# A change to a kernel

A Trainium2 kernel in raw Bass. Each change is traced through the code before it is run; then its result is given, and at the end why.

## The inputs

From the reference program:

~~~python
kernel_name = 'mk_conv_preact_d1_conv_nhwc384_r2_3da043'
_drawn_inputs = setup_inputs
def setup_inputs(seed: int=0):
    np.random.seed(seed)
    _w = jnp.asarray
    def _rec_inputs():
        import jax
        import jax.numpy as jnp
        _gk = jax.random.key(seed)
        x = 0.0001064 + 1 * jax.random.normal(jax.random.fold_in(_gk, 1), (2, 128, 128, 192), jnp.float32)
        return x
    x = _rec_inputs()
    def _L0_conv_setup():
        import jax, jax.numpy as jnp
        import numpy as np
        WINDOW = (1, 5, 20)
        FILL = 1.0
        def box_sum(x, axis, w):
            if w == 1:
                return x
            lo = w // 2
            hi = w - lo - 1
            xm = jnp.moveaxis(x, axis, -1)
            shp = xm.shape
            xr = xm.reshape(-1, 1, shp[-1])
            k = jnp.ones((1, 1, w), x.dtype)
            y = jax.lax.conv_general_dilated(xr, k, window_strides=(1,), padding=[(lo, hi)])
            return jnp.moveaxis(y.reshape(shp), -1, axis)
        key = jax.random.key(seed)
        x = jax.random.normal(key, (2, 128, 128, 192), dtype=jnp.float32)
        return {'x': x}
    _L0_conv_all = _L0_conv_setup()
    _L0_conv_in = {k: v for k, v in _L0_conv_all.items() if k in ()}
    del _L0_conv_all
    return {'x': x}
def setup_inputs(seed=0):
    import zlib
    import numpy as np
    out = dict(_drawn_inputs(seed))
    spreads = {}
    factors = {}
    for name, (base, spread) in spreads.items():
        noise = np.random.default_rng([zlib.crc32(name.encode()), seed]).standard_normal(out[name].shape)
        drawn = base * np.exp(spread * noise) if base else spread * noise
        out[name] = jnp.asarray(drawn.astype(out[name].dtype))
    for name, factor in factors.items():
        out[name] = (out[name] * factor).astype(out[name].dtype)
    return out
~~~

## The kernel

This version passes the check below.

~~~python
from contextlib import ExitStack
import concourse.bass as bass
from concourse import mybir
F32 = mybir.dt.float32
ALU = mybir.AluOpType
ACT = mybir.ActivationFunctionType
AX = mybir.AxisListType
BATCH, ROWS, W, C = 2, 128, 128, 192
GROUPS = 32
GC = C // GROUPS
W_WIN, C_WIN = 5, 20
W_LO = W_WIN // 2
C_LO = C_WIN // 2
C_HI = C_WIN - C_LO - 1
EPS = 1e-5
TINY = 1e-26
CA = 128
CB = C - CA
NA = CA + C_LO
B0 = CA - C_HI - 1
NB = C - B0
PAIR = 2
STEP = 8
PPS = STEP // PAIR
STEPS = ROWS // STEP
TOTAL = BATCH * STEPS
PCOLS = PAIR * C
TILES = PCOLS // 128
QUAD = 2
SLOTS = 24
HOME = (8, 0)
CHUNK = 32
CHUNKS = ROWS // CHUNK
SPC = CHUNK // STEP
STATS_STEPS = 3
SHARES = ((0, 11), (11, 22), (22, 32))
COEF_STEP = CHUNKS * STATS_STEPS
HALF_COUNT = CHUNK * GC // 2
TRIPLES = 2 * CHUNKS
def static(v):
    return isinstance(v, int)
def wait_count(eng, sem, count):
    if not static(count) or count > 0:
        eng.wait_ge(sem, count)
def window_ratio_kernel(nc, x, out):
    ctx = ExitStack()
    with ctx:
        sb = lambda name, shape: ctx.enter_context(nc.sbuf_tensor(name, shape, F32))
        ps = lambda name: ctx.enter_context(nc.psum_tensor(name, [128, 512], F32))
        sem = lambda name: ctx.enter_context(nc.semaphore(name))
        xs = sb("xs", [128, SLOTS * STEP, C])
        xc = [sb(f"xc{i}", [128, PPS, PCOLS]) for i in range(2)]
        xc2 = [sb(f"xc2_{i}", [128, PPS, PCOLS]) for i in range(2)]
        s2 = [sb(f"s2_{i}", [128, PCOLS]) for i in range(2)]
        u = [sb(f"u_{i}", [128, PCOLS]) for i in range(2)]
        r0 = [sb(f"r0_{i}", [128, PCOLS]) for i in range(2)]
        q = [sb(f"q_{i}", [128, PCOLS]) for i in range(2)]
        t1 = sb("t1", [128, PPS, PCOLS])
        t2 = sb("t2", [128, PPS, PCOLS])
        b5 = sb("b5", [128, W])
        b5d = sb("b5d", [128, W])
        b20a = sb("b20a", [128, NA])
        b20b = sb("b20b", [128, PAIR, NB])
        b20a_r = [sb(f"b20a_r{b}", [128, NA]) for b in range(BATCH)]
        b20b_r = [sb(f"b20b_r{b}", [128, PAIR, NB]) for b in range(BATCH)]
        mean_c = [sb(f"mean_c{b}", [128, C]) for b in range(BATCH)]
        averager = sb("averager", [128, 128])
        tiny_bias = sb("tiny_bias", [128, 1])
        triples = sb("triples", [128, GROUPS, TRIPLES, 3])
        dev = sb("dev", [128, GROUPS, TRIPLES])
        mean_sum = sb("mean_sum", [128, GROUPS])
        dev_sum = sb("dev_sum", [128, GROUPS])
        m2_sum = sb("m2_sum", [128, GROUPS])
        ssq_c = sb("ssq_c", [128, CA + 2 * CB])
        inv_var = sb("inv_var", [128, 2])
        S = [ps("S0"), ps("S1")]
        U = [ps("U0"), ps("U1")]
        D = [ps("D0"), ps("D1")]
        N = [ps("N0"), ps("N1")]
        mean_ps = D[0][:, PCOLS:PCOLS + GROUPS]
        var_ps = D[1][:, PCOLS:PCOLS + 2]
        loaded = [[sem(f"loaded{b}_{j}") for j in range(CHUNKS)] for b in range(BATCH)]
        consts_ready = sem("consts_ready")
        pool_own = sem("pool_own")
        dve_own = sem("dve_own")
        mean_sum_ready = sem("mean_sum_ready")
        mean_in_psum = sem("mean_in_psum")
        ssq_ready = sem("ssq_ready")
        var_in_psum = sem("var_in_psum")
        mean_ready = sem("mean_ready")
        b20_ready = sem("b20_ready")
        xc_ready = sem("xc_ready")
        xc2_ready = sem("xc2_ready")
        s_ready = sem("s_ready")
        u_ready = sem("u_ready")
        s2_ready = sem("s2_ready")
        us_ready = sem("us_ready")
        d_ready = sem("d_ready")
        n_ready = sem("n_ready")
        r0_ready = sem("r0_ready")
        q_ready = sem("q_ready")
        t1_ready = sem("t1_ready")
        t2_ready = sem("t2_ready")
        ratio_ready = sem("ratio_ready")
        out_ready = sem("out_ready")
        stored = [sem("stored0"), sem("stored1")]
        block = ctx.enter_context(nc.Block())
        def x_rows(step, b, first=0, count=STEP):
            at = (step - b * STEPS + HOME[b]) * STEP + first
            return xs[:, bass.ds(at, count), :]
        def dram_rows(t, b, step, count):
            return t[b, bass.ds((step - b * STEPS) * STEP, count * STEP), :, :].rearrange("h w c -> w h c")
        def load_second_half(sp, t):
            sp.wait_ge(stored[t % 2], 16 * (t // 2 + 1))
            at = (HOME[0] + t) * STEP
            sp.dma_start(xs[:, at:at + STEP, :], dram_rows(x, 1, STEPS + STEPS // 2 + t, 1))\
              .then_inc(loaded[1][CHUNKS // 2 + t // SPC], 16)
        @block.sync
        def _(sp):
            for j in range(CHUNKS):
                sp.dma_start(xs[:, (HOME[0] + j * SPC) * STEP:(HOME[0] + (j + 1) * SPC) * STEP, :],
                             dram_rows(x, 0, j * SPC, SPC)).then_inc(loaded[0][j], 16)
            for j in range(CHUNKS // 2):
                sp.dma_start(xs[:, (HOME[1] + j * SPC) * STEP:(HOME[1] + (j + 1) * SPC) * STEP, :],
                             dram_rows(x, 1, STEPS + j * SPC, SPC)).then_inc(loaded[1][j], 16)
            def store(t, b, parity):
                sp.wait_ge(out_ready, (PPS // QUAD) * (t + 1))
                sp.dma_start(dram_rows(out, b, t, 1), x_rows(t, b)).then_inc(stored[parity], 16)
            reused = STEPS // 2
            for t in range(reused):
                store(t, 0, t % 2)
                if t:
                    load_second_half(sp, t - 1)
            store(reused, 0, 0)
            load_second_half(sp, reused - 1)
            store(reused + 1, 0, 1)
            with sp.Fori(reused // 2 + 1, STEPS // 2) as i:
                store(2 * i, 0, 0)
                store(2 * i + 1, 0, 1)
            with sp.Fori(STEPS // 2, STEPS) as i:
                store(2 * i, 1, 0)
                store(2 * i + 1, 1, 1)
            for parity in range(2):
                sp.wait_ge(stored[parity], 16 * TOTAL // 2)
        def wait_loaded(eng, b, chunk):
            eng.wait_ge(loaded[b][chunk], 16 * SPC if b and chunk >= CHUNKS // 2 else 16)
        @block.gpsimd
        def _(pool):
            own = [0]
            def band(ap, conditions):
                nc.gpsimd.memset(ap, 1.0).then_inc(pool_own, 1)
                own[0] += 1
                for base, channel, pattern in conditions:
                    pool.wait_ge(pool_own, own[0])
                    nc.gpsimd.affine_select(out=ap, in_=ap, compare_op=ALU.is_ge, fill=0.0, base=base,
                                            pattern=pattern, channel_multiplier=channel)\
                      .then_inc(pool_own, 1)
                    own[0] += 1
            band(b5[:, :], [(W_LO, -1, [[1, W]]), (W_LO, 1, [[-1, W]])])
            band(b20a[:, :], [(C_HI, -1, [[1, NA]]), (C_LO, 1, [[-1, NA]])])
            band(b20b[:, :, :], [
                (B0 - CA + C_HI, -1, [[CB, PAIR], [1, NB]]), (CA - B0 + C_LO, 1, [[-CB, PAIR], [-1, NB]]),
                (0, 1, [[-CB, PAIR], [0, NB]]), (CB - 1, -1, [[CB, PAIR], [0, NB]])])
            pool.wait_ge(pool_own, own[0])
            nc.gpsimd.memset(averager[:, :], 1.0 / (TRIPLES * 128)).then_inc(consts_ready, 1)
            def centre(t, b, buf):
                wait_count(pool, s_ready, PPS * (t - 1))
                wait_count(pool, xc2_ready, t - 1)
                rows = x_rows(t, b).rearrange("p (n r) c -> p n r c", r=PAIR)
                for c0, c1 in ((0, CA), (CA, C)):
                    to = xc[buf][:, :, PAIR * c0:PAIR * c1].rearrange("p n (r c) -> p n r c", r=PAIR)
                    mean = mean_c[b][:, c0:c1].unsqueeze(1).unsqueeze(1).to_broadcast([128, PPS, PAIR, c1 - c0])
                    last = nc.gpsimd.tensor_tensor(to, rows[:, :, :, c0:c1], mean, ALU.subtract)
                last.then_inc(xc_ready, 1)
            for b in range(BATCH):
                for j in range(CHUNKS):
                    wait_loaded(pool, b, j)
                pool.wait_ge(mean_ready, b + 1)
                if b == 0:
                    centre(0, b, 0)
                    centre(1, b, 1)
                with pool.Fori(b * STEPS // 2 + (b == 0), (b + 1) * STEPS // 2) as i:
                    centre(2 * i, b, 0)
                    centre(2 * i + 1, b, 1)
        @block.scalar
        def _(act):
            def square_xc(t, buf):
                act.wait_ge(xc_ready, t + 1)
                wait_count(act, u_ready, PPS * (t - 1))
                nc.scalar.activation(xc2[buf][:, :, :], xc[buf][:, :, :], ACT.Square).then_inc(xc2_ready, 1)
            def first_stage(n, k):
                act.wait_ge(s_ready, n + 1)
                wait_count(act, n_ready, n - 1)
                nc.scalar.activation(s2[k % 2][:, :], S[k % 2][:, 0:PCOLS], ACT.Square).then_inc(s2_ready, 1)
                act.wait_ge(u_ready, n + 1)
                wait_count(act, d_ready, n - 1)
                nc.scalar.activation(u[k % 2][:, :], U[k % 2][:, 0:PCOLS], ACT.Copy).then_inc(us_ready, 1)
            def invert(n, k):
                act.wait_ge(d_ready, n + 1)
                wait_count(act, q_ready, n - 1)
                nc.scalar.activation(r0[k % 2][:, :], D[k % 2][:, 0:PCOLS], ACT.Abs_reciprocal_sqrt,
                                     bias=tiny_bias[:, 0:1]).then_inc(r0_ready, 1)
                act.wait_ge(r0_ready, n + 1)
                wait_count(act, t2_ready, n - 1)
                nc.scalar.activation(q[k % 2][:, :], r0[k % 2][:, :], ACT.Square).then_inc(q_ready, 1)
            def two_steps(i, last=False):
                for k in range(2 * PPS):
                    n = 2 * PPS * i + k
                    if not (last and k == 2 * PPS - 1):
                        first_stage(n + 1, k + 1)
                    invert(n, k)
                    if k % PPS == 1 and not (last and k > PPS):
                        square_xc(2 * i + k // PPS + 1, (k // PPS + 1) % 2)
            act.wait_ge(consts_ready, 2)
            square_xc(0, 0)
            first_stage(0, 0)
            two_steps(0)
            with act.Fori(1, TOTAL // 2 - 1) as i:
                two_steps(i)
            two_steps(TOTAL // 2 - 1, last=True)
        @block.tensor
        def _(pe):
            def first_stage(n, t, k):
                pair, buf = k % PPS, (k // PPS) % 2
                tiles = lambda a: [a[buf][:, pair, 128 * j:128 * (j + 1)] for j in range(TILES)]
                if k % PPS == 0:
                    pe.wait_ge(xc_ready, t + 1)
                wait_count(pe, s2_ready, n - 1)
                for j, tile in enumerate(tiles(xc)):
                    mm = nc.tensor.matmul(S[k % 2][:, 128 * j:128 * (j + 1)], tile, b5[:, :], start=True, stop=True)
                mm.then_inc(s_ready, 1)
                if k % PPS == 0:
                    pe.wait_ge(xc2_ready, t + 1)
                wait_count(pe, us_ready, n - 1)
                for j, tile in enumerate(tiles(xc2)):
                    mm = nc.tensor.matmul(U[k % 2][:, 128 * j:128 * (j + 1)], tile, b5d[:, :], start=True, stop=True)
                mm.then_inc(u_ready, 1)
            def box20(bank, data, b):
                o = bank[:, 0:PCOLS].rearrange("p (r c) -> p r c", r=PAIR)
                nc.tensor.matmul(o[:, 0, 0:NA], data[:, 0:128], b20a_r[b][:, :], start=True, stop=False,
                                 skip_group_check=True)
                nc.tensor.matmul(o[:, 1, 0:NA], data[:, 128:256], b20a_r[b][:, :], start=False, stop=False,
                                 skip_group_check=True)
                return nc.tensor.matmul(o[:, :, B0:C], data[:, 256:384], b20b_r[b][:, :, :], start=False, stop=True,
                                        skip_group_check=True)
            def second_stage(n, k, b, extra=None):
                pe.wait_ge(us_ready, n + 1)
                wait_count(pe, t1_ready, n - 1)
                mm = box20(D[k % 2], u[k % 2], b)
                if extra is not None:
                    mm = extra()
                mm.then_inc(d_ready, 1)
                pe.wait_ge(s2_ready, n + 1)
                wait_count(pe, t2_ready, n - 1)
                box20(N[k % 2], s2[k % 2], b).then_inc(n_ready, 1)
            def average_means(b):
                pe.wait_ge(mean_sum_ready, b + 1)
                return nc.tensor.matmul(mean_ps, averager[:, :], mean_sum[:, :], start=True, stop=True)
            def average_squares(b):
                pe.wait_ge(ssq_ready, b + 1)
                nc.tensor.matmul(var_ps[:, 0:1], ssq_c[:, 0:CA], averager[:, 0:1], start=True, stop=True)
                return nc.tensor.matmul(var_ps[:, 1:2], ssq_c[:, CA:CA + 2 * CB], averager[:, 0:1],
                                        start=True, stop=True)
            def two_steps(i, b, last=False, extras=None):
                for k in range(2 * PPS):
                    n = 2 * PPS * i + k
                    if not (last and k == 2 * PPS - 1):
                        first_stage(n + 1, 2 * i + (k + 1) // PPS, k + 1)
                    second_stage(n, k, b, (extras or {}).get(k))
            pe.wait_ge(consts_ready, 2)
            average_means(0).then_inc(mean_in_psum, 1)
            average_squares(0).then_inc(var_in_psum, 1)
            first_stage(0, 0, 0)
            pe.wait_ge(b20_ready, 1)
            two_steps(0, 0)
            with pe.Fori(1, COEF_STEP // 2) as i:
                two_steps(i, 0)
            two_steps(COEF_STEP // 2, 0, extras={0: lambda: average_means(1), 7: lambda: average_squares(1)})
            two_steps(COEF_STEP // 2 + 1, 0)
            pe.wait_ge(b20_ready, 2)
            with pe.Fori(STEPS // 2, TOTAL // 2 - 1) as i:
                two_steps(i, 1)
            two_steps(TOTAL // 2 - 1, 1, last=True)
        @block.vector
        def _(dve):
            own = [0]
            def link(ins):
                own[0] += 1
                ins.then_inc(dve_own, 1)
                dve.wait_ge(dve_own, own[0])
            def measure(b, chunk, g0, g1):
                for g in range(g0, g1):
                    rows = xs[:, bass.ds((HOME[b] + SPC * chunk) * STEP, CHUNK), g * GC:(g + 1) * GC]
                    to = triples[:, g, bass.ds(2 * chunk, 2), :].rearrange("p a b -> p (a b)")
                    last = nc.vector.bn_stats(to, rows)
                return last
            def sum_means():
                nc.vector.tensor_reduce(mean_sum[:, :], triples[:, :, :, 1], AX.X, ALU.add).then_inc(mean_sum_ready, 1)
            def spread_mean(b):
                mean_g = mean_ps.unsqueeze(2)
                nc.vector.tensor_copy(mean_c[b][:, :].rearrange("p (g c) -> p g c", g=GROUPS),
                                      mean_g.to_broadcast([128, GROUPS, GC])).then_inc(mean_ready, 1)
                link(nc.vector.tensor_tensor(dev[:, :, :], triples[:, :, :, 1],
                                             mean_g.to_broadcast([128, GROUPS, TRIPLES]), ALU.subtract))
            def sum_squares():
                link(nc.vector.tensor_tensor(dev[:, :, :], dev[:, :, :], dev[:, :, :], ALU.mult))
                link(nc.vector.tensor_reduce(dev_sum[:, :], dev[:, :, :], AX.X, ALU.add))
                link(nc.vector.tensor_reduce(m2_sum[:, :], triples[:, :, :, 2], AX.X, ALU.add))
                link(nc.vector.scalar_tensor_tensor(m2_sum[:, :], dev_sum[:, :], float(HALF_COUNT), m2_sum[:, :],
                                                    ALU.mult, ALU.add))
                link(nc.vector.tensor_copy(ssq_c[:, 0:C].rearrange("p (g c) -> p g c", g=GROUPS),
                                           m2_sum[:, :].unsqueeze(2).to_broadcast([128, GROUPS, GC])))
                nc.vector.tensor_copy(ssq_c[:, C:C + CB], ssq_c[:, CA:C]).then_inc(ssq_ready, 1)
            def fold_variance(b):
                link(nc.vector.tensor_scalar(inv_var[:, :], var_ps, 1.0 / HALF_COUNT, EPS, ALU.mult, ALU.add))
                link(nc.vector.reciprocal(inv_var[:, :], inv_var[:, :]))
                nc.vector.tensor_scalar(b20a_r[b][:, :], b20a[:, :], inv_var[:, 0:1], None, ALU.mult)
                nc.vector.tensor_scalar(b20b_r[b][:, :, :], b20b[:, :, :], inv_var[:, 1:2], None, ALU.mult)\
                  .then_inc(b20_ready, 1)
            def quotient(n, k):
                dve.wait_ge(q_ready, n + 1)
                nc.vector.scalar_tensor_tensor(t1[:, k, :], D[k % 2][:, 0:PCOLS], -TINY, q[k % 2][:, :],
                                               ALU.add, ALU.mult).then_inc(t1_ready, 1)
                dve.wait_ge(n_ready, n + 1)
                nc.vector.scalar_tensor_tensor(t2[:, k, :], N[k % 2][:, 0:PCOLS], TINY, q[k % 2][:, :],
                                               ALU.add, ALU.mult).then_inc(t2_ready, 1)
            def finish(t, n, k, b):
                f = lambda a: a[:, k - QUAD + 1:k + 1, :].rearrange("p a b -> p (a b)")
                rows = x_rows(t, b, PAIR * (k - QUAD + 1), PAIR * QUAD).rearrange("p a b -> p (a b)")
                dve.wait_ge(t2_ready, n + 1)
                nc.vector.scalar_tensor_tensor(f(t1), f(t1), 2.0, f(t2), ALU.add, ALU.mult)\
                  .then_inc(ratio_ready, 1)
                dve.wait_ge(ratio_ready, (PPS // QUAD) * t + k // QUAD + 1)
                nc.vector.scalar_tensor_tensor(rows, f(t1), 1.0, rows, ALU.min, ALU.add).then_inc(out_ready, 1)
            def step(t, b, before=None):
                for k in range(PPS):
                    n = PPS * t + k
                    if before and k in before:
                        before[k]()
                    quotient(n, k)
                    if k % QUAD == QUAD - 1:
                        finish(t, n, k, b)
            nc.vector.memset(tiny_bias[:, :], -TINY)
            dve.wait_ge(consts_ready, 1)
            link(nc.vector.tensor_scalar(b5d[:, :], b5[:, :], -float(W_WIN), None, ALU.mult))
            for e in range(W_LO):
                for w in (e, W - 1 - e):
                    last = nc.vector.tensor_scalar(b5d[:, w:w + 1], b5[:, w:w + 1], -float(W_LO + 1 + e), None,
                                                   ALU.mult)
            last.then_inc(consts_ready, 1)
            for j in range(CHUNKS):
                wait_loaded(dve, 0, j)
                last = measure(0, j, 0, GROUPS)
            link(last)
            sum_means()
            dve.wait_ge(mean_in_psum, 1)
            spread_mean(0)
            sum_squares()
            dve.wait_ge(var_in_psum, 1)
            fold_variance(0)
            for j in range(CHUNKS):
                wait_loaded(dve, 1, j)
                for s, (g0, g1) in enumerate(SHARES):
                    step(STATS_STEPS * j + s, 0)
                    last = measure(1, j, g0, g1)
            link(last)
            sum_means()
            def take_mean():
                dve.wait_ge(q_ready, PPS * COEF_STEP + 1)
                spread_mean(1)
            step(COEF_STEP, 0, before={0: take_mean})
            sum_squares()
            def take_variance():
                dve.wait_ge(q_ready, PPS * (COEF_STEP + 2))
                fold_variance(1)
            step(COEF_STEP + 1, 0, before={PPS - 1: take_variance})
            with dve.Fori(COEF_STEP + 2, STEPS) as t:
                step(t, 0)
            with dve.Fori(STEPS, TOTAL) as t:
                step(t, 1)
def kernel(x):
    import numpy as np
    import concourse.bacc as bacc
    from concourse.bass_utils import run_bass_kernel_spmd
    nc = bacc.Bacc("TRN2", target_bir_lowering=False, num_devices=1)
    x = np.ascontiguousarray(x)
    x_dram = nc.dram_tensor("x", x.shape, F32, kind="ExternalInput").ap()
    out_dram = nc.dram_tensor("out", x.shape, F32, kind="ExternalOutput").ap()
    window_ratio_kernel(nc, x_dram, out_dram)
    r = run_bass_kernel_spmd(nc, [{"x": x}], core_ids=[0])
    return r.results[0]["out"]
~~~

## The check

Each version is built for the chip and then run in the instruction-level simulator with its race detector on. The run must end, and the outputs must be finite and agree with the reference within bounds. A version can fail by a data race, a semaphore race, a deadlock, NaN or inf, wrong values, a read of memory that it has not written, or a refusal by the build. The simulator fills memory that was never written with NaN and refuses most reads of bytes that still belong to an earlier tile. The race detector takes semaphore waits and drains, with what follows from them, as order. Queue order serves between TensorE's matmuls and transposes, except in the row-tile case below; on another engine it does not order a compute instruction's write after an earlier compute instruction's read, whatever the distance. It also counts as data races, when nothing orders them, two engines on one PSUM bank and 32-partition quadrant, reads included; two matmuls from different row tiles of one tiling mode into one bank and quadrant; and two Pool instructions in which different Q7 cores both read or both write the same 16 partitions, the cores being counted from each operand's start partition. A wait on an engine's compute instruction covers its earlier compute instructions. Most reads of SBUF or PSUM bytes last written under another tensor's name are refused, padding included.

## Change 1, to the kernel above

~~~diff
--- before.py
+++ after.py
@@ -32,11 +32,15 @@
 CHUNK = 32
 CHUNKS = ROWS // CHUNK
 SPC = CHUNK // STEP
-STATS_STEPS = 3
-SHARES = ((0, 11), (11, 22), (22, 32))
-COEF_STEP = CHUNKS * STATS_STEPS
+STATS_FROM = 5
+STATS_STEPS = 2
+COEF_STEP = STEPS - 2
+MEAN_PAIR, VAR_PAIR = 0, 5
 HALF_COUNT = CHUNK * GC // 2
 TRIPLES = 2 * CHUNKS
+RAW = STEPS // 2
+LOADS = 8
+LOAD_STEPS = STEPS // LOADS
 def static(v):
     return isinstance(v, int)
 def wait_count(eng, sem, count):
@@ -65,6 +69,9 @@
         b20b_r = [sb(f"b20b_r{b}", [128, PAIR, NB]) for b in range(BATCH)]
         mean_c = [sb(f"mean_c{b}", [128, C]) for b in range(BATCH)]
         averager = sb("averager", [128, 128])
+        c1_row = sb("c1_row", [128, W])
+        c1_mean = sb("c1_mean", [128, PCOLS])
+        mean_tiles = sb("mean_tiles", [128, CA + 2 * CB])
         tiny_bias = sb("tiny_bias", [128, 1])
         triples = sb("triples", [128, GROUPS, TRIPLES, 3])
         dev = sb("dev", [128, GROUPS, TRIPLES])
@@ -79,7 +86,15 @@
         N = [ps("N0"), ps("N1")]
         mean_ps = D[0][:, PCOLS:PCOLS + GROUPS]
         var_ps = D[1][:, PCOLS:PCOLS + 2]
-        loaded = [[sem(f"loaded{b}_{j}") for j in range(CHUNKS)] for b in range(BATCH)]
+        mean_tiles_ps = D[1][:, PCOLS + 2:PCOLS + 4]
+        loaded0 = [sem(f"loaded0_{j}") for j in range(LOADS)]
+        loaded1 = [sem(f"loaded1_{j}") for j in range(CHUNKS)]
+        raw_copied = sem("raw_copied")
+        raw_kept = sem("raw_kept")
+        mean_tiles_ready = sem("mean_tiles_ready")
+        mean_tiles_in_psum = sem("mean_tiles_in_psum")
+        c1_mean_ready = sem("c1_mean_ready")
+        raw_centred = sem("raw_centred")
         consts_ready = sem("consts_ready")
         pool_own = sem("pool_own")
         dve_own = sem("dve_own")
@@ -99,6 +114,7 @@
         n_ready = sem("n_ready")
         r0_ready = sem("r0_ready")
         q_ready = sem("q_ready")
+        measured = sem("measured")
         t1_ready = sem("t1_ready")
         t2_ready = sem("t2_ready")
         ratio_ready = sem("ratio_ready")
@@ -110,31 +126,41 @@
             return xs[:, bass.ds(at, count), :]
         def dram_rows(t, b, step, count):
             return t[b, bass.ds((step - b * STEPS) * STEP, count * STEP), :, :].rearrange("h w c -> w h c")
-        def load_second_half(sp, t):
-            sp.wait_ge(stored[t % 2], 16 * (t // 2 + 1))
-            at = (HOME[0] + t) * STEP
-            sp.dma_start(xs[:, at:at + STEP, :], dram_rows(x, 1, STEPS + STEPS // 2 + t, 1))\
-              .then_inc(loaded[1][CHUNKS // 2 + t // SPC], 16)
+        def tiles_of(rows, c0, c1):
+            return rows.rearrange("p (n r) c -> p n r c", r=PAIR)[:, :, :, c0:c1]
+        def raw_box(n, count=1):
+            flat = xs[:, 0:RAW * STEP, :].rearrange("p r c -> p (r c)")
+            return flat[:, bass.ds(n * PCOLS, count * PCOLS)]
+        def centre(eng, ops, t, b, buf):
+            wait_count(eng, s_ready, PPS * (t - 1))
+            wait_count(eng, xc2_ready, t - 1)
+            for c0, c1 in ((0, CA), (CA, C)):
+                to = xc[buf][:, :, PAIR * c0:PAIR * c1].rearrange("p n (r c) -> p n r c", r=PAIR)
+                mean = mean_c[b][:, c0:c1].unsqueeze(1).unsqueeze(1).to_broadcast([128, PPS, PAIR, c1 - c0])
+                last = ops.tensor_tensor(to, tiles_of(x_rows(t, b), c0, c1), mean, ALU.subtract)
+            last.then_inc(xc_ready, 1)
         @block.sync
         def _(sp):
-            for j in range(CHUNKS):
-                sp.dma_start(xs[:, (HOME[0] + j * SPC) * STEP:(HOME[0] + (j + 1) * SPC) * STEP, :],
-                             dram_rows(x, 0, j * SPC, SPC)).then_inc(loaded[0][j], 16)
-            for j in range(CHUNKS // 2):
-                sp.dma_start(xs[:, (HOME[1] + j * SPC) * STEP:(HOME[1] + (j + 1) * SPC) * STEP, :],
-                             dram_rows(x, 1, STEPS + j * SPC, SPC)).then_inc(loaded[1][j], 16)
+            for j in range(LOADS):
+                at = (HOME[0] + j * LOAD_STEPS) * STEP
+                sp.dma_start(xs[:, at:at + LOAD_STEPS * STEP, :],
+                             dram_rows(x, 0, j * LOAD_STEPS, LOAD_STEPS)).then_inc(loaded0[j], 16)
             def store(t, b, parity):
                 sp.wait_ge(out_ready, (PPS // QUAD) * (t + 1))
                 sp.dma_start(dram_rows(out, b, t, 1), x_rows(t, b)).then_inc(stored[parity], 16)
-            reused = STEPS // 2
-            for t in range(reused):
+            def load1(t):
+                at = (HOME[1] + t) * STEP
+                sp.dma_start(xs[:, at:at + STEP, :], dram_rows(x, 1, STEPS + t, 1)).then_inc(loaded1[t // SPC], 16)
+            for t in range(RAW + 1):
                 store(t, 0, t % 2)
+                if t < RAW:
+                    sp.wait_ge(s2_ready, PPS * (t + 1))
+                    load1(t)
                 if t:
-                    load_second_half(sp, t - 1)
-            store(reused, 0, 0)
-            load_second_half(sp, reused - 1)
-            store(reused + 1, 0, 1)
-            with sp.Fori(reused // 2 + 1, STEPS // 2) as i:
+                    sp.wait_ge(stored[(t - 1) % 2], 16 * ((t - 1) // 2 + 1))
+                    load1(RAW + t - 1)
+            store(RAW + 1, 0, 1)
+            with sp.Fori(RAW // 2 + 1, STEPS // 2) as i:
                 store(2 * i, 0, 0)
                 store(2 * i + 1, 0, 1)
             with sp.Fori(STEPS // 2, STEPS) as i:
@@ -142,8 +168,8 @@
                 store(2 * i + 1, 1, 1)
             for parity in range(2):
                 sp.wait_ge(stored[parity], 16 * TOTAL // 2)
-        def wait_loaded(eng, b, chunk):
-            eng.wait_ge(loaded[b][chunk], 16 * SPC if b and chunk >= CHUNKS // 2 else 16)
+        def wait_loaded1(eng, chunk):
+            eng.wait_ge(loaded1[chunk], 16 * SPC)
         @block.gpsimd
         def _(pool):
             own = [0]
@@ -163,78 +189,119 @@
                 (0, 1, [[-CB, PAIR], [0, NB]]), (CB - 1, -1, [[CB, PAIR], [0, NB]])])
             pool.wait_ge(pool_own, own[0])
             nc.gpsimd.memset(averager[:, :], 1.0 / (TRIPLES * 128)).then_inc(consts_ready, 1)
-            def centre(t, b, buf):
+            def copy_raw(t, buf):
                 wait_count(pool, s_ready, PPS * (t - 1))
-                wait_count(pool, xc2_ready, t - 1)
-                rows = x_rows(t, b).rearrange("p (n r) c -> p n r c", r=PAIR)
                 for c0, c1 in ((0, CA), (CA, C)):
                     to = xc[buf][:, :, PAIR * c0:PAIR * c1].rearrange("p n (r c) -> p n r c", r=PAIR)
-                    mean = mean_c[b][:, c0:c1].unsqueeze(1).unsqueeze(1).to_broadcast([128, PPS, PAIR, c1 - c0])
-                    last = nc.gpsimd.tensor_tensor(to, rows[:, :, :, c0:c1], mean, ALU.subtract)
-                last.then_inc(xc_ready, 1)
-            for b in range(BATCH):
-                for j in range(CHUNKS):
-                    wait_loaded(pool, b, j)
-                pool.wait_ge(mean_ready, b + 1)
-                if b == 0:
-                    centre(0, b, 0)
-                    centre(1, b, 1)
-                with pool.Fori(b * STEPS // 2 + (b == 0), (b + 1) * STEPS // 2) as i:
-                    centre(2 * i, b, 0)
-                    centre(2 * i + 1, b, 1)
+                    last = nc.gpsimd.tensor_copy(to, tiles_of(x_rows(t, 0), c0, c1))
+                last.then_inc(raw_copied, 1)
+            def centre_raw(t):
+                box = raw_box(PPS * t, PPS).rearrange("p (n w) -> p n w", n=PPS)
+                nc.gpsimd.tensor_tensor(box, box, c1_mean[:, :].unsqueeze(1).to_broadcast([128, PPS, PCOLS]),
+                                        ALU.subtract).then_inc(raw_centred, 1)
+            for t in range(RAW):
+                if t % LOAD_STEPS == 0:
+                    pool.wait_ge(loaded0[t // LOAD_STEPS], 16)
+                copy_raw(t, t % 2)
+            for j in range(RAW // LOAD_STEPS, LOADS):
+                pool.wait_ge(loaded0[j], 16)
+            pool.wait_ge(c1_mean_ready, 1)
+            pool.wait_ge(raw_kept, PPS * RAW)
+            pool.wait_ge(s_ready, PPS * RAW)
+            centre_raw(0)
+            pool.wait_ge(mean_ready, 1)
+            centre(pool, nc.gpsimd, 1, 0, 1)
+            centre_raw(1)
+            with pool.Fori(1, RAW // 2) as i:
+                for buf in range(2):
+                    centre(pool, nc.gpsimd, 2 * i + buf, 0, buf)
+                    centre_raw(2 * i + buf)
+            with pool.Fori(RAW // 2, STEPS // 2) as i:
+                for buf in range(2):
+                    centre(pool, nc.gpsimd, 2 * i + buf, 0, buf)
+            for j in range(CHUNKS):
+                wait_loaded1(pool, j)
+            pool.wait_ge(mean_ready, 2)
+            with pool.Fori(STEPS // 2, STEPS) as i:
+                for buf in range(2):
+                    centre(pool, nc.gpsimd, 2 * i + buf, 1, buf)
         @block.scalar
         def _(act):
             def square_xc(t, buf):
                 act.wait_ge(xc_ready, t + 1)
                 wait_count(act, u_ready, PPS * (t - 1))
                 nc.scalar.activation(xc2[buf][:, :, :], xc[buf][:, :, :], ACT.Square).then_inc(xc2_ready, 1)
-            def first_stage(n, k):
-                act.wait_ge(s_ready, n + 1)
+            def first_stage(n, t, k, raw):
+                if raw:
+                    act.wait_ge(raw_centred, t + 1)
+                    source = raw_box(n)
+                else:
+                    act.wait_ge(s_ready, n + 1)
+                    source = S[k % 2][:, 0:PCOLS]
                 wait_count(act, n_ready, n - 1)
-                nc.scalar.activation(s2[k % 2][:, :], S[k % 2][:, 0:PCOLS], ACT.Square).then_inc(s2_ready, 1)
+                nc.scalar.activation(s2[k % 2][:, :], source, ACT.Square).then_inc(s2_ready, 1)
                 act.wait_ge(u_ready, n + 1)
                 wait_count(act, d_ready, n - 1)
                 nc.scalar.activation(u[k % 2][:, :], U[k % 2][:, 0:PCOLS], ACT.Copy).then_inc(us_ready, 1)
-            def invert(n, k):
+            def take_root(n, k):
                 act.wait_ge(d_ready, n + 1)
                 wait_count(act, q_ready, n - 1)
                 nc.scalar.activation(r0[k % 2][:, :], D[k % 2][:, 0:PCOLS], ACT.Abs_reciprocal_sqrt,
                                      bias=tiny_bias[:, 0:1]).then_inc(r0_ready, 1)
+            def square_root(n, k):
                 act.wait_ge(r0_ready, n + 1)
                 wait_count(act, t2_ready, n - 1)
                 nc.scalar.activation(q[k % 2][:, :], r0[k % 2][:, :], ACT.Square).then_inc(q_ready, 1)
-            def two_steps(i, last=False):
+            def square_xc(t, half, buf):
+                if half == 0:
+                    act.wait_ge(xc_ready, t + 1)
+                    wait_count(act, u_ready, PPS * (t - 1))
+                part = slice(half * PPS // 2, (half + 1) * PPS // 2)
+                ins = nc.scalar.activation(xc2[buf][:, part, :], xc[buf][:, part, :], ACT.Square)
+                if half:
+                    ins.then_inc(xc2_ready, 1)
+            def two_steps(i, raw=False, to_raw=False, last=False):
                 for k in range(2 * PPS):
                     n = 2 * PPS * i + k
-                    if not (last and k == 2 * PPS - 1):
-                        first_stage(n + 1, k + 1)
-                    invert(n, k)
-                    if k % PPS == 1 and not (last and k > PPS):
-                        square_xc(2 * i + k // PPS + 1, (k // PPS + 1) % 2)
+                    end = k == 2 * PPS - 1
+                    if not (last and end):
+                        first_stage(n + 1, 2 * i + (k + 1) // PPS, k + 1, to_raw if end else raw)
+                    take_root(n, k)
+                    if k % PPS in (1, 2) and not (last and k >= PPS):
+                        square_xc(2 * i + k // PPS + 1, k % PPS - 1, (k // PPS + 1) % 2)
+                    square_root(n, k)
             act.wait_ge(consts_ready, 2)
-            square_xc(0, 0)
-            first_stage(0, 0)
-            two_steps(0)
-            with act.Fori(1, TOTAL // 2 - 1) as i:
+            for n in range(PPS * RAW):
+                act.wait_ge(s_ready, n + 1)
+                nc.scalar.activation(raw_box(n), S[n % 2][:, 0:PCOLS], ACT.Copy).then_inc(raw_kept, 1)
+            for half in range(2):
+                square_xc(0, half, 0)
+            first_stage(0, 0, 0, True)
+            two_steps(0, True, True)
+            with act.Fori(1, RAW // 2 - 1) as i:
+                two_steps(i, True, True)
+            two_steps(RAW // 2 - 1, True, False)
+            with act.Fori(RAW // 2, TOTAL // 2 - 1) as i:
                 two_steps(i)
             two_steps(TOTAL // 2 - 1, last=True)
         @block.tensor
         def _(pe):
-            def first_stage(n, t, k):
-                pair, buf = k % PPS, (k // PPS) % 2
-                tiles = lambda a: [a[buf][:, pair, 128 * j:128 * (j + 1)] for j in range(TILES)]
-                if k % PPS == 0:
-                    pe.wait_ge(xc_ready, t + 1)
-                wait_count(pe, s2_ready, n - 1)
-                for j, tile in enumerate(tiles(xc)):
-                    mm = nc.tensor.matmul(S[k % 2][:, 128 * j:128 * (j + 1)], tile, b5[:, :], start=True, stop=True)
-                mm.then_inc(s_ready, 1)
+            def box5(bank, data, k, weights):
+                for j in range(TILES):
+                    tile = data[(k // PPS) % 2][:, k % PPS, 128 * j:128 * (j + 1)]
+                    mm = nc.tensor.matmul(bank[k % 2][:, 128 * j:128 * (j + 1)], tile, weights[:, :],
+                                          start=True, stop=True)
+                return mm
+            def first_stage(n, t, k, raw):
+                if not raw:
+                    if k % PPS == 0:
+                        pe.wait_ge(xc_ready, t + 1)
+                    wait_count(pe, s2_ready, n - 1)
+                    box5(S, xc, k, b5).then_inc(s_ready, 1)
                 if k % PPS == 0:
                     pe.wait_ge(xc2_ready, t + 1)
                 wait_count(pe, us_ready, n - 1)
-                for j, tile in enumerate(tiles(xc2)):
-                    mm = nc.tensor.matmul(U[k % 2][:, 128 * j:128 * (j + 1)], tile, b5d[:, :], start=True, stop=True)
-                mm.then_inc(u_ready, 1)
+                box5(U, xc2, k, b5d).then_inc(u_ready, 1)
             def box20(bank, data, b):
                 o = bank[:, 0:PCOLS].rearrange("p (r c) -> p r c", r=PAIR)
                 nc.tensor.matmul(o[:, 0, 0:NA], data[:, 0:128], b20a_r[b][:, :], start=True, stop=False,
@@ -256,27 +323,42 @@
             def average_means(b):
                 pe.wait_ge(mean_sum_ready, b + 1)
                 return nc.tensor.matmul(mean_ps, averager[:, :], mean_sum[:, :], start=True, stop=True)
+            def average_tiles(to, data):
+                for j in range(2):
+                    mm = nc.tensor.matmul(to[:, j:j + 1], data[:, 128 * j:128 * (j + 1)], averager[:, 0:1],
+                                          start=True, stop=True)
+                return mm
             def average_squares(b):
                 pe.wait_ge(ssq_ready, b + 1)
-                nc.tensor.matmul(var_ps[:, 0:1], ssq_c[:, 0:CA], averager[:, 0:1], start=True, stop=True)
-                return nc.tensor.matmul(var_ps[:, 1:2], ssq_c[:, CA:CA + 2 * CB], averager[:, 0:1],
-                                        start=True, stop=True)
-            def two_steps(i, b, last=False, extras=None):
+                return average_tiles(var_ps, ssq_c)
+            def two_steps(i, b, raw=False, to_raw=False, last=False, extras=None):
                 for k in range(2 * PPS):
                     n = 2 * PPS * i + k
-                    if not (last and k == 2 * PPS - 1):
-                        first_stage(n + 1, 2 * i + (k + 1) // PPS, k + 1)
+                    end = k == 2 * PPS - 1
+                    if not (last and end):
+                        first_stage(n + 1, 2 * i + (k + 1) // PPS, k + 1, to_raw if end else raw)
                     second_stage(n, k, b, (extras or {}).get(k))
             pe.wait_ge(consts_ready, 2)
+            for t in range(RAW):
+                pe.wait_ge(raw_copied, t + 1)
+                for pair in range(PPS):
+                    wait_count(pe, raw_kept, PPS * t + pair - 1)
+                    box5(S, xc, PPS * t + pair, b5).then_inc(s_ready, 1)
             average_means(0).then_inc(mean_in_psum, 1)
+            pe.wait_ge(mean_tiles_ready, 1)
+            average_tiles(mean_tiles_ps, mean_tiles).then_inc(mean_tiles_in_psum, 1)
             average_squares(0).then_inc(var_in_psum, 1)
-            first_stage(0, 0, 0)
+            first_stage(0, 0, 0, True)
             pe.wait_ge(b20_ready, 1)
-            two_steps(0, 0)
-            with pe.Fori(1, COEF_STEP // 2) as i:
+            two_steps(0, 0, True, True)
+            with pe.Fori(1, RAW // 2 - 1) as i:
+                two_steps(i, 0, True, True)
+            pe.wait_ge(raw_kept, PPS * RAW)
+            two_steps(RAW // 2 - 1, 0, True, False)
+            with pe.Fori(RAW // 2, COEF_STEP // 2) as i:
                 two_steps(i, 0)
-            two_steps(COEF_STEP // 2, 0, extras={0: lambda: average_means(1), 7: lambda: average_squares(1)})
-            two_steps(COEF_STEP // 2 + 1, 0)
+            two_steps(COEF_STEP // 2, 0, extras={MEAN_PAIR: lambda: average_means(1),
+                                                 VAR_PAIR: lambda: average_squares(1)})
             pe.wait_ge(b20_ready, 2)
             with pe.Fori(STEPS // 2, TOTAL // 2 - 1) as i:
                 two_steps(i, 1)
@@ -288,11 +370,12 @@
                 own[0] += 1
                 ins.then_inc(dve_own, 1)
                 dve.wait_ge(dve_own, own[0])
-            def measure(b, chunk, g0, g1):
-                for g in range(g0, g1):
-                    rows = xs[:, bass.ds((HOME[b] + SPC * chunk) * STEP, CHUNK), g * GC:(g + 1) * GC]
-                    to = triples[:, g, bass.ds(2 * chunk, 2), :].rearrange("p a b -> p (a b)")
-                    last = nc.vector.bn_stats(to, rows)
+            def measure(b, chunk, g0, count):
+                at = (HOME[b] + SPC * chunk) * STEP
+                for g in range(count):
+                    rows = xs[:, at:at + CHUNK, bass.ds((g0 + g) * GC, GC)]
+                    to = triples[:, bass.ds(g0 + g, 1), 2 * chunk:2 * chunk + 2, :]
+                    last = nc.vector.bn_stats(to.rearrange("p g a b -> p (g a b)"), rows)
                 return last
             def sum_means():
                 nc.vector.tensor_reduce(mean_sum[:, :], triples[:, :, :, 1], AX.X, ALU.add).then_inc(mean_sum_ready, 1)
@@ -340,42 +423,63 @@
                     quotient(n, k)
                     if k % QUAD == QUAD - 1:
                         finish(t, n, k, b)
+            def sum_and_spread_tiles():
+                dve.wait_ge(mean_sum_ready, 1)
+                link(nc.vector.tensor_copy(mean_tiles[:, 0:C].rearrange("p (g c) -> p g c", g=GROUPS),
+                                           mean_sum[:, :].unsqueeze(2).to_broadcast([128, GROUPS, GC])))
+                nc.vector.tensor_copy(mean_tiles[:, C:C + CB], mean_tiles[:, CA:C]).then_inc(mean_tiles_ready, 1)
+            def spread_c1_mean():
+                dve.wait_ge(mean_tiles_in_psum, 1)
+                for j in range(TILES):
+                    col = mean_tiles_ps[:, j // 2:j // 2 + 1]
+                    last = nc.vector.tensor_scalar(c1_mean[:, 128 * j:128 * (j + 1)], c1_row[:, :], col, None,
+                                                   ALU.mult)
+                last.then_inc(c1_mean_ready, 1)
             nc.vector.memset(tiny_bias[:, :], -TINY)
-            dve.wait_ge(consts_ready, 1)
-            link(nc.vector.tensor_scalar(b5d[:, :], b5[:, :], -float(W_WIN), None, ALU.mult))
+            link(nc.vector.memset(c1_row[:, :], float(W_WIN)))
             for e in range(W_LO):
                 for w in (e, W - 1 - e):
-                    last = nc.vector.tensor_scalar(b5d[:, w:w + 1], b5[:, w:w + 1], -float(W_LO + 1 + e), None,
-                                                   ALU.mult)
-            last.then_inc(consts_ready, 1)
+                    last = nc.vector.memset(c1_row[:, w:w + 1], float(W_LO + 1 + e))
+            link(last)
+            dve.wait_ge(consts_ready, 1)
+            nc.vector.scalar_tensor_tensor(b5d[:, :], b5[:, :], -1.0, c1_row[:, :], ALU.mult, ALU.mult)\
+              .then_inc(consts_ready, 1)
             for j in range(CHUNKS):
-                wait_loaded(dve, 0, j)
+                for load in range(j * LOADS // CHUNKS, (j + 1) * LOADS // CHUNKS):
+                    dve.wait_ge(loaded0[load], 16)
                 last = measure(0, j, 0, GROUPS)
             link(last)
             sum_means()
+            sum_and_spread_tiles()
             dve.wait_ge(mean_in_psum, 1)
             spread_mean(0)
+            dve.wait_ge(mean_ready, 1)
+            dve.wait_ge(s_ready, PPS * RAW)
+            centre(dve, nc.vector, 0, 0, 0)
+            spread_c1_mean()
             sum_squares()
             dve.wait_ge(var_in_psum, 1)
             fold_variance(0)
-            for j in range(CHUNKS):
-                wait_loaded(dve, 1, j)
-                for s, (g0, g1) in enumerate(SHARES):
-                    step(STATS_STEPS * j + s, 0)
-                    last = measure(1, j, g0, g1)
-            link(last)
+            with dve.Fori(0, STATS_FROM) as t:
+                step(t, 0)
+            share = GROUPS // STATS_STEPS
+            for turn, chunk in enumerate((0, 2, 1, 3)):
+                with dve.Fori(0, STATS_STEPS) as s:
+                    step(STATS_FROM + STATS_STEPS * turn + s, 0)
+                    wait_loaded1(dve, chunk)
+                    measure(1, chunk, share * s, share).then_inc(measured, 1)
+            dve.wait_ge(measured, CHUNKS * STATS_STEPS)
             sum_means()
+            with dve.Fori(STATS_FROM + CHUNKS * STATS_STEPS, COEF_STEP) as t:
+                step(t, 0)
             def take_mean():
-                dve.wait_ge(q_ready, PPS * COEF_STEP + 1)
+                dve.wait_ge(q_ready, PPS * COEF_STEP + MEAN_PAIR + 1)
                 spread_mean(1)
-            step(COEF_STEP, 0, before={0: take_mean})
-            sum_squares()
             def take_variance():
-                dve.wait_ge(q_ready, PPS * (COEF_STEP + 2))
+                dve.wait_ge(q_ready, PPS * COEF_STEP + VAR_PAIR + 1)
                 fold_variance(1)
-            step(COEF_STEP + 1, 0, before={PPS - 1: take_variance})
-            with dve.Fori(COEF_STEP + 2, STEPS) as t:
-                step(t, 0)
+            step(COEF_STEP, 0, before={0: take_mean, 1: sum_squares})
+            step(COEF_STEP + 1, 0, before={VAR_PAIR - PPS: take_variance})
             with dve.Fori(STEPS, TOTAL) as t:
                 step(t, 1)
 def kernel(x):
~~~

### Trace

**Step 1. Inventory, in diff order.**
- Constants: COEF_STEP 12→14, RAW=8, LOADS=8, LOAD_STEPS=2, STATS_FROM=5, extras at pairs 0 and 5.
- SBUF: adds `c1_row`, `c1_mean`, `mean_tiles`. PSUM: adds `mean_tiles_ps`, D[1] columns 386:388.
- Semaphores: `loaded0`, `loaded1`, `raw_copied`, `raw_kept`, `mean_tiles_ready`, `mean_tiles_in_psum`, `c1_mean_ready`, `raw_centred`, `measured`.
- Helpers: `raw_box` over xs slots 0..7; `centre` now runs on two engines.
- Sync: finer loads, and batch 1 loaded stepwise into slots 0..15.
- Pool: `copy_raw`, `centre_raw`. Scalar: raw copies out of S, square in halves, root and square split. Tensor: 32 raw S boxes up front, none for steps 0..7 later.
- Vector: dynamic `measure`, mean tiles, c1_mean, new b5d form, new schedule.

**Step 2. Space.** In bytes per partition: xs 147456, xc and xc2 24576, s2/u/r0/q 12288, t1/t2 12288, b5/b5d 1024, b20 masks 552+592, scaled masks 1104+1184, mean_c 1536, averager 512, new tensors 512+1536+1024, tiny_bias 4, triples 3072, dev 1024, three sums 384, ssq_c 1024, inv_var 8. The total is 211700. The limit is about 208 KiB = 212992. Rounding to 32 bytes adds 172, giving 211872. It fits with about 1.1 KiB left. There are about 45 semaphores, below the 256 on the core, of which some are reserved.

**Step 3. Raw pass.** `copy_raw(t, t % 2)` waits `s_ready` 4(t-1): t=2 waits 4 (step 0 read), t=7 waits 24 (step 5 read, same buffer). PE waits `raw_kept` n-1 before S[n%2]: n=2 waits 1, n=31 waits 30. The scalar copy waits n+1 and writes `raw_box(n)`, elements 384n; n=31 ends at 12288 = 64 rows × 192, exactly slots 0..7. No load touches these slots at the start. Both bank orders are closed.

**Step 4. Do s_ready counts stay right?** Raw gives 32; raw first stages add none; n=32 makes 33, and scalar waits n+1=33. PE writes S[0] for n=32 after `raw_kept` 32, waited before `two_steps(RAW // 2 - 1...)`. n=34 waits `s2_ready` 33, covering the read for n=32. In the second pass, xc for t=8 waits `s_ready` 28 and `xc2_ready` 7; the raw matmul readers were all covered by the earlier wait for 32. t=10 waits 36. Counts hold.

**Step 5. xc_ready has two incrementing engines: can Pool's t=1 meet ACT's wait for 1?** Pool does `pool.wait_ge(c1_mean_ready, 1)` before `centre(..., 1, ...)`. DVE increments `c1_mean_ready` in `spread_c1_mean()`, after `centre(dve, nc.vector, 0, 0, 0)`. The check counts a wait on an engine's compute instruction as covering that engine's earlier compute instructions, so the DVE increment comes first. No semaphore race. DVE's centre follows `mean_ready` 1 and `s_ready` 32, so it does not overwrite xc[0] under a matmul.

**Step 6. Values of the raw route.** The S tile puts channels on partitions and w on columns. Tiles 0 and 1 hold channels 0..127 of rows 0 and 1; tile 2 holds channels 128..191 twice. `mean_tiles` has 0..191 then 128..191 again, so column `j // 2` = 0,0,1 is right. The averager value 1/(8·128) turns summed triple means into the mean. c1_row is 3,4,5,…,5,4,3, the window counts at zero padding; S minus count·mean equals the box of the centred data. b5d is -b5·c1_row, the same numbers as before.

**Step 7. Operand legality.** `tensor_scalar(c1_mean..., c1_row, col)` takes a [128,1] pointer scalar in PSUM. The Trainium skill (PSUM page) says pointer scalars do not count toward the single PSUM tensor input, and its DVE pages treat such scalars as existing. Pool touches only SBUF. DVE's centre has three free dimensions, within the three-dimensional pattern. `triples` with `bass.ds(g0 + g, 1)` flattens to six elements.

**Step 8. D[1] sharing.** `average_tiles(mean_tiles_ps...)` is followed by `average_squares(0)` in the same bank. DVE reads `mean_tiles_ps` before `sum_squares`, whose last copy raises `ssq_ready`; PE waits for it. No collision. Each `start=True` clears bits only, and these products do not accumulate.

**Step 9. Raw boxes afterwards.** `centre_raw(0)` waits `raw_kept` 32. ACT for t waits `raw_centred` t+1. Sync overwrites slot t after `s2_ready` 4(t+1), so all four boxes are read, and Pool's write precedes through `raw_centred`. Slot 8+t-1 is rewritten after `stored[(t-1) % 2]` reaches 16((t-1)//2+1); the next store of that parity is issued afterwards, so the count is exact. `loaded1` waits use the full 64.

**Step 10. ACT reordering.** At k=1 `square_xc` half 0 waits `xc_ready` t+2 before `square_root(4t+1)`. Pool's centre(t+1) needs only `s_ready` 4t and `xc2_ready` t, both earlier. Halves are 0:2 and 2:4; only the second increments, and that covers the first. PE needs it at k=3, while ACT issues it at k=2. The loops cover i=0, 1..2, 3, 4..14, 15, and PE matches them with n=24 raw and n=32 not.

**Step 11. Can DVE wait on loads that wait on DVE?** Steps go 0..4, then pairs (5,6),(7,8),(9,10),(11,12), then 13, 14, 15. After step 5, chunk 0 needs load 3, issued in sync trip 3. After step 7, chunk 2 needs load 11, in trip 4. After step 9, chunk 1 needs load 7, in trip 7. After step 11, chunk 3 needs load 15, in trip 8, which needs store 8. All are available. `measured` reaches 8, and covers triples before `sum_means` and xs reads before the batch 1 writes. Earlier triples reads were linked or covered by `mean_sum_ready`.

**Step 12. Batch 1 statistics.** The mean goes at n=56 in D[0]; DVE waits `q_ready` 57, and D[0] is rewritten at n=58 only after t1 57, which follows `take_mean`. Variance goes at n=61 in D[1]: `ssq_ready` 2 comes before quotient(57). DVE waits `q_ready` 62 before quotient(61), and D[1] at n=63 waits t1 62. ACT at k=5 of i=7 waits `xc_ready` 17 before q 62; Pool needs `mean_ready` 2 (given at q 57), `s_ready` 60, `xc2_ready` 15 and all loads, so there is no cycle. `b20_ready` 2 comes from step 15 pair 1; second_stage(64) follows it.

**Step 13. DVE write-after-read.** Batch 0 bn_stats reads of xs are covered by `link(last)`; centre(0)'s row read is covered through `xc_ready` and the later q chain. `mean_sum` is rewritten after `mean_in_psum`, and its DVE reader is linked. `ssq_c` is rewritten after `var_in_psum`.

**Step 14. Weighing.** No fault was found. The riskiest access is batch 1's load over the raw boxes, closed by `sp.wait_ge(s2_ready, PPS * (t + 1))`; next is the shared `xc_ready`, closed by the `c1_mean_ready` wait. Residual doubt lies in the tight space and in register use of the dynamic `measure`, on which the printed lines say nothing. The forecast is a pass.

Verdict before the run: it passes the check (chance of passing: 83 in 100).

### Result

The version passed the check.

## Why change 1 passed

A near version deadlocked:

~~~text
DeadlockException: Deadlock detected!
simulate(): machine quiescent with 8 timeline(s) still parked — deadlock:
  Core 0: ACT waits for PE, PE waits for ACT.
  The program has branches, so an instruction said to be still to come may never run.
  Core 0: ACT is stuck at I-583 (EventSemaphore, just before kernel.py:245): u_ready (Sem130) is 4 and must be >= 5. PE I-1387 (Matmult, kernel.py:291) would add 1, but comes 3 instructions after I-1384, where PE is stuck; 51 more instructions would add to it.
[cut]
~~~

From that version to this one:

~~~diff
--- before.py
+++ after.py
@@ -253,10 +253,11 @@
                 wait_count(act, t2_ready, n - 1)
                 nc.scalar.activation(q[k % 2][:, :], r0[k % 2][:, :], ACT.Square).then_inc(q_ready, 1)
-            def square_xc(t, pair, buf):
-                if pair == 0:
+            def square_xc(t, half, buf):
+                if half == 0:
                     act.wait_ge(xc_ready, t + 1)
                     wait_count(act, u_ready, PPS * (t - 1))
-                ins = nc.scalar.activation(xc2[buf][:, pair, :], xc[buf][:, pair, :], ACT.Square)
-                if pair == PPS - 1:
+                part = slice(half * PPS // 2, (half + 1) * PPS // 2)
+                ins = nc.scalar.activation(xc2[buf][:, part, :], xc[buf][:, part, :], ACT.Square)
+                if half:
                     ins.then_inc(xc2_ready, 1)
             def two_steps(i, raw=False, to_raw=False, last=False):
@@ -267,6 +268,6 @@
                         first_stage(n + 1, 2 * i + (k + 1) // PPS, k + 1, to_raw if end else raw)
                     take_root(n, k)
-                    if not (last and k >= PPS):
-                        square_xc(2 * i + k // PPS + 1, k % PPS, (k // PPS + 1) % 2)
+                    if k % PPS in (1, 2) and not (last and k >= PPS):
+                        square_xc(2 * i + k // PPS + 1, k % PPS - 1, (k // PPS + 1) % 2)
                     square_root(n, k)
             act.wait_ge(consts_ready, 2)
@@ -274,6 +275,6 @@
                 act.wait_ge(s_ready, n + 1)
                 nc.scalar.activation(raw_box(n), S[n % 2][:, 0:PCOLS], ACT.Copy).then_inc(raw_kept, 1)
-            for pair in range(PPS):
-                square_xc(0, pair, 0)
+            for half in range(2):
+                square_xc(0, half, 0)
             first_stage(0, 0, 0, True)
             two_steps(0, True, True)
~~~

The tightest place is the scalar queue's new split of `square_xc`. At k = 3 of `two_steps(0)`, ACT runs `first_stage(4, …)`, which waits for `u_ready` 5. PE adds that fifth count only after `pe.wait_ge(xc2_ready, t + 1)` with t = 1, so `xc2_ready` must be 2. ACT itself must therefore finish squaring step 1 before it reaches `first_stage(4)`.

Here `if k % PPS in (1, 2)` issues half 0 at k = 1 and half 1 at k = 2. Half 1 carries `ins.then_inc(xc2_ready, 1)`, so it precedes the wait at k = 3.

The near version cut the square into four parts, one at each k. The incrementing part, `pair == PPS - 1`, came at k = 3, after `first_stage(4)` in the same iteration. The message fits: ACT is stuck with `u_ready` at 4 needing 5. PE I-1387 would supply it, but PE is stuck at I-1384, three instructions earlier. The message's visible part does not name the semaphore at I-1384; by the code it is likely the `xc2_ready` wait. The rule comes from the code: ACT's queue waits in order, so an increment placed behind a wait that needs it never fires. The original kernel squared the whole step at k = 1.

The trace in hindsight. Step 10 decided it: "PE needs it at k=3, while ACT issues it at k=2". That is the ordering whose loss deadlocked the near version. Step 14 ranked the loads over the raw boxes and the shared `xc_ready` as riskiest instead and did not single out this order.

The recounts hold, among them 211700 bytes, `q_ready` 57 and 62, and the load trips 3, 4, 7 and 8.

The pass settles the two doubts left in Step 14: the space, about 1.1 KiB below the assumed limit, and the build of the dynamic `measure`. It shows nothing about the chip.

To carry over. When work that feeds another engine is split across iterations of an in-order queue, find which piece carries the increment and check that it comes before the first wait on that queue which the other engine can meet only after receiving it.
